# A change to a kernel

A Trainium2 kernel in Tile for eight cores. Each change is traced through the code before it is run; then its result is given, and at the end why.

## The inputs

From the reference program:

~~~python
kernel_name = 'mk_adj_preln_d4_adj_r2_1638ee'
~~~

The reference program's inputs, by name, type and shape, before any split over the cores:

~~~text
x: bfloat16 [3327, 64]
adj: bfloat16 [3327, 3327]
L0_gnn_W1: bfloat16 [64, 64]
L0_gnn_wih1: bfloat16 [192, 64]
L0_gnn_whh1: bfloat16 [192, 64]
L0_gnn_bih1: bfloat16 [192]
L0_gnn_bhh1: bfloat16 [192]
L0_gnn_W2: bfloat16 [64, 64]
L0_gnn_wih2: bfloat16 [192, 64]
L0_gnn_whh2: bfloat16 [192, 64]
L0_gnn_bih2: bfloat16 [192]
L0_gnn_bhh2: bfloat16 [192]
L1_gnn_W: bfloat16 [64, 64]
L1_gnn_att_self: bfloat16 [8, 8]
L1_gnn_att_neigh: bfloat16 [8, 8]
L1_gnn_bias: bfloat16 [8, 8]
L2_gnn_W0: bfloat16 [64, 64]
L2_gnn_b0: bfloat16 [64]
L2_gnn_W1: bfloat16 [64, 64]
L2_gnn_b1: bfloat16 [64]
L2_gnn_W2: bfloat16 [64, 64]
L2_gnn_b2: bfloat16 [64]
L3_gnn_weight: bfloat16 [64, 64]
L3_gnn_bias: bfloat16 [64]
~~~

## The kernel

This version passes the check below.

~~~python
import contextlib
import numpy as np
import ml_dtypes
import concourse.bass as bass
import concourse.tile as tile
from concourse import mybir
from concourse.expressions_rust import smin
F32 = mybir.dt.float32
BF = mybir.dt.bfloat16
U16 = mybir.dt.uint16
U32 = mybir.dt.uint32
I32 = mybir.dt.int32
ALU = mybir.AluOpType
ACTF = mybir.ActivationFunctionType
AX = mybir.AxisListType
ET = mybir.EngineType
N, D = 3327, 64
P, T, RK = 104, 4, 8
ROWS = P * T
HR = ROWS // 2
NT = RK * T
SLOTS = RK * ROWS
BASE = [ROWS * r for r in range(7)] + [N - ROWS]
KC, RM = 4, 32
ZROW = 4096
GAP = 1e-5
EPS = 1e-5
RS_A = 0.375 ** 0.2
RS_MAGIC = float(round(0x5F375A86 + np.log2(RS_A) * 2.0 ** 23))
RS_1 = -10.0 * RS_A ** 2 / 3.0
RS_0 = 5.0 * RS_A ** 4
def input_shard_spec():
    return {}
def _consts():
    i = np.arange(P)
    parts = {}
    cols = []
    def add(name, a):
        full = np.zeros((128, a.shape[1]), np.float32)
        full[: a.shape[0]] = a
        parts[name] = (sum(c.shape[1] for c in cols), a.shape[1])
        cols.append(full)
    later = (i[:, None] > i[None, :]).astype(np.float32)
    add("ident", np.eye(128))
    add("rank1", 128.0 * np.eye(P) - later)
    onehot = np.zeros((P, 63))
    onehot[:, 31] = 1.0
    add("onehot", onehot)
    k = np.arange(128)
    tile_of = np.where(k % 32 < RK, T * (k % 32) + k // 32, -1)
    add("latert", -(tile_of[:, None] > np.arange(NT)[None, :]).astype(np.float32))
    add("prefix", 1.0 - later - np.eye(P))
    add("ones", np.ones((128, 128)))
    add("iota1", np.tile(np.arange(1, RM + 1)[None, :], (P, 1)))
    add("block", (np.arange(64)[:, None] // 8 == np.arange(8)[None, :]).astype(np.float32))
    add("dup", (i[:, None] != P - 1).astype(np.float32))
    pack = np.concatenate(cols, 1).astype(ml_dtypes.bfloat16)
    return pack, parts
def kernel(tc, ins, outs):
    nc = tc.nc
    pid = nc.sync.partition_id()
    base = smin(pid * ROWS, N - ROWS)
    out = outs[0]
    x, adj = ins["x"], ins["adj"]
    pack_np, parts = _consts()
    pack_d = nc.inline_tensor(pack_np, name="cpack")
    feats_d = nc.dram_tensor("feats_d", [ZROW + 1, 72], BF)
    V, A, G, PE, SP = nc.vector, nc.scalar, nc.gpsimd, nc.tensor, nc.sync
    with contextlib.ExitStack() as es:
        cst = es.enter_context(tc.sbuf_pool(name="cst", bufs=1))
        big = es.enter_context(tc.sbuf_pool(name="big", bufs=1))
        wk = es.enter_context(tc.sbuf_pool(name="wk", bufs=2))
        pT = es.enter_context(tc.psum_pool(name="pT", bufs=2))
        pU = es.enter_context(tc.psum_pool(name="pU", bufs=2))
        pG = es.enter_context(tc.psum_pool(name="pG", bufs=2))
        pS = es.enter_context(tc.psum_pool(name="pS", bufs=2))
        ev0 = big.tile([P, RK, T * D], BF, name="ev0")
        evh = {(s, h): big.tile([P, RK, 2 * D], BF, name=f"ev{s}{h}") for s in ("h1", "h3", "ya", "yb", "h4", "x4") for h in range(2)}
        fview = feats_d[0:SLOTS, :].rearrange("(r t p) f -> p r t f", r=RK, t=T, p=P)
        cc = es.enter_context(tc.collective(
            replica_groups=[list(range(RK))],
            shared_outs=[ev0[:]] + [e[:] for e in evh.values()] + [feats_d[:, :]], sems=15))
        es.enter_context(tc.manual_schedule(engines={ET.PE, ET.Activation, ET.DVE, ET.Pool, ET.SP}))
        sem_i = [0]
        def send(dst, src, pat):
            s = cc.sems[sem_i[0]]
            sem_i[0] += 1
            inc = cc.remote_dma_broadcast_einops(dst, src, remote_sem=s, repeat=pat)
            return (s, inc, dst)
        def arrive(tok):
            cc.wait_inc(tok[0], tok[1], acquire=[tok[2]])
        def weave(ga, gb, lag=1):
            for _ in range(lag):
                next(ga, None)
            live = [ga, gb]
            while live:
                for g in list(live):
                    try:
                        next(g)
                    except StopIteration:
                        live.remove(g)
        def with_bg(g, *bs):
            for _ in g:
                for b in bs:
                    next(b, None)
                yield
        def run(g):
            for _ in g:
                pass
        x_loc = cst.tile([P, T, D], BF, name="x_loc")
        cp = cst.tile([128, pack_np.shape[1]], BF, name="cp")
        rows = big.tile([P, T, N + 1], BF, name="rows")
        adj_loc = adj[bass.ds(base, ROWS), :].rearrange("(t p) j -> p t j", p=P)
        r27 = cst.tile([P, T, P], BF, name="r27")
        wg, wihr, whhr, wh = {}, {}, {}, {}
        def load(ap, shape, nm, eng=SP):
            w = cst.tile(shape, BF, name=nm)
            eng.dma_start(out=w[:], in_=ap)
            return w
        def load_gru(l, eng):
            wihr[l] = load(ins[f"L0_gnn_wih{l}"][:, :].rearrange("(g p) f -> p g f", p=64), [64, 3, 64], f"wih{l}", eng)
            whhr[l] = load(ins[f"L0_gnn_whh{l}"][:, :].rearrange("(g p) f -> p g f", p=64), [64, 3, 64], f"whh{l}", eng)
        def load_gru_w(l, eng):
            wg[l] = load(ins[f"L0_gnn_W{l}"][:, :], [64, 64], f"wg{l}", eng)
        def load_gru_b(l, eng):
            bih, bhh = ins[f"L0_gnn_bih{l}"], ins[f"L0_gnn_bhh{l}"]
            eng.dma_start(out=wh[l][64:65, 64:256], in_=bih[:].rearrange("(o d) -> o d", o=1))
            eng.dma_start(out=wh[l][65:66, 64:192], in_=bhh[0:128].rearrange("(o d) -> o d", o=1))
            eng.dma_start(out=wh[l][65:66, 0:64], in_=bhh[128:192].rearrange("(o d) -> o d", o=1))
        A.dma_start(out=cp[:], in_=pack_d[:, :])
        load_gru(1, A)
        SP.dma_start(out=x_loc[:], in_=x[bass.ds(base, ROWS), :].rearrange("(t p) f -> p t f", p=P))
        for t in range(2):
            SP.dma_start(out=rows[:, t, 0:N], in_=adj_loc[:, t, :])
        V.memset(r27[:, :, P - 1:P], 0.0)
        warm = cst.tile([128, 416], BF, name="warm")
        V.memset(warm[:], 0.0)
        zrow = cst.tile([1, 72], BF, name="zrow")
        V.memset(zrow[:], 0.0)
        wact = cst.tile([P, 1], F32, name="wact")
        A.activation(wact[:], warm[0:P, 0:1], ACTF.Tanh)
        for l in (1, 2):
            wh[l] = cst.tile([66, 256], BF, name=f"wh{l}")
            V.memset(wh[l][:], 0.0)
        load_gru_w(1, A)
        load_gru_b(1, A)
        def C(name, k=P):
            o, w = parts[name]
            return cp[0:k, o:o + w]
        ident = C("ident")[:, 0:P]
        id64 = C("ident", 64)[:, 0:64]
        ones1 = C("ones")[0:1, 0:P]
        nbias = cst.tile([P, 1], F32, name="nbias")
        V.memset(nbias[:], -3584.0)
        hTs = [cst.tile([66, HR], BF, name=f"hT{k}") for k in range(2)]
        for k in range(2):
            V.memset(hTs[k][64:66, :], 1.0)
        keys = [big.tile([P, SLOTS, 2], U16, name=f"keys{k}") for k in range(2)]
        for k in range(2):
            V.memset(keys[k][:, 2911:2912, 1], 0)
        def key_iota(k):
            G.iota(keys[k][:, 0:2912, 0], pattern=[[1, 2912]], base=0, channel_multiplier=0)
            G.iota(keys[k][:, 2912:3328, 0], pattern=[[1, 416]], base=2912, channel_multiplier=0)
        key_iota(0)
        key_iota(1)
        def ln_gen(xin, outb, nm, h=2):
            st = wk.tile([P, h, 6], F32, name=f"{nm}_st")
            for t in range(h):
                V.bn_stats(st[:, t, :], xin[:, t, :])
            mv = wk.tile([P, h, 2], F32, name=f"{nm}_mv")
            for t in range(h):
                V.bn_aggr(mv[:, t, :], st[:, t, :])
            yield
            ve = wk.tile([P, h], F32, name=f"{nm}_ve")
            V.tensor_scalar(out=ve[:], in0=mv[:, :, 1], scalar1=EPS, scalar2=None, op0=ALU.add)
            d = wk.tile([P, h, D], F32, name=f"{nm}_d")
            V.tensor_tensor(out=d[:], in0=xin, in1=mv[:, :, 0:1].to_broadcast([P, h, D]), op=ALU.subtract)
            y0 = wk.tile([P, h], F32, name=f"{nm}_y0")
            V.tensor_scalar(out=y0[:].bitcast(I32), in0=ve[:].bitcast(I32), scalar1=-0.5, scalar2=RS_MAGIC,
                            op0=ALU.mult, op1=ALU.add)
            yield
            s = wk.tile([P, h], F32, name=f"{nm}_s")
            V.tensor_tensor(out=s[:], in0=y0[:], in1=y0[:], op=ALU.mult)
            yield
            w = wk.tile([P, h], F32, name=f"{nm}_w")
            V.tensor_tensor(out=w[:], in0=s[:], in1=ve[:], op=ALU.mult)
            yield
            q = wk.tile([P, h], F32, name=f"{nm}_q")
            V.scalar_tensor_tensor(out=q[:], in0=w[:], scalar=RS_1, in1=w[:], op0=ALU.add, op1=ALU.mult)
            yield
            y = wk.tile([P, h], F32, name=f"{nm}_y")
            V.scalar_tensor_tensor(out=y[:], in0=q[:], scalar=RS_0, in1=y0[:], op0=ALU.add, op1=ALU.mult)
            yield
            V.scalar_tensor_tensor(out=outb, in0=d[:], scalar=0.0,
                                   in1=y[:].unsqueeze(2).to_broadcast([P, h, D]), op0=ALU.max, op1=ALU.mult)
        def small(shape, dt=F32):
            return pS.tile(shape, dt, name="small")
        def tps(shape):
            return pT.tile(shape, BF, name="trp")
        def upsum(h):
            return pU.tile([128, HR], F32, name="ups")
        ATILES = [4 * r + t for r in range(RK) for t in (0, 1)]
        BTILES = [4 * r + t for r in range(RK) for t in (2, 3)]
        def hop_mm(ps, H, M, h, tiles, first, last):
            for q, jt in enumerate(tiles):
                hf = q % 2
                PE.matmul(ps[hf * 64:hf * 64 + 64, :], H(jt), M[:, jt, h * HR:(h + 1) * HR],
                          start=first and q < 2, stop=last and q >= len(tiles) - 2, skip_group_check=True)
        def halves(s):
            def H(jt):
                r, t = divmod(jt, T)
                return evh[s, t // 2][:, r, (t % 2) * D:(t % 2 + 1) * D]
            return H
        def hop(H, M, mid=None, fill=None):
            pa, pb = upsum(0), upsum(1)
            hop_mm(pa, H, M, 0, ATILES, True, False)
            hop_mm(pb, H, M, 1, ATILES, True, False)
            hop_mm(pa, H, M, 0, BTILES, False, True)
            ua = usb(0, pa)
            hop_mm(pb, H, M, 1, BTILES[:10], False, False)
            if mid:
                mid(ua)
            hop_mm(pb, H, M, 1, BTILES[10:], False, True)
            ub = usb(1, pb)
            return ua, ub
        def evac(dst, src, eng):
            if eng == 0:
                V.tensor_copy(out=dst, in_=src)
            else:
                A.copy(out=dst, in_=src)
        def tr_local(h, hl, eng=1, early=False):
            ps = pG.tile([64, HR], BF, name="pg") if early else small([64, HR], BF)
            for t in range(2):
                PE.transpose(ps[:, t * P:(t + 1) * P], hl[:, t * D:(t + 1) * D], ident)
            evac(hTs[h][0:64, :], ps[:], eng)
            return hTs[h]
        def usb(h, ps, eng=1):
            u = wk.tile([128, HR], BF, name=f"u_sb{h}")
            evac(u[:], ps[:], eng)
            return u
        h0l = cst.tile([P, T, D], BF, name="h0l")
        g_ln0 = ln_gen(x_loc[:], h0l[:], "ln0", T)
        run(g_ln0)
        V.memset(rows[:, 2, 0:1], 0.0)
        tok0 = send(ev0[:], h0l[:].rearrange("p t f -> p (t f)"), "R p f -> S p R f")
        arrive(tok0)
        for t in range(2, T):
            SP.dma_start(out=rows[:, t, 0:N], in_=adj_loc[:, t, :])
        load_gru(2, SP)
        load_gru_w(2, SP)
        load_gru_b(2, SP)
        wa = load(ins["L1_gnn_W"][:, :], [64, 64], "wa")
        atts = cst.tile([64, 2], BF, name="atts")
        SP.dma_start(out=atts[:, 0:1], in_=ins["L1_gnn_att_self"][:, :].rearrange("h (d o) -> (h d) o", o=1))
        SP.dma_start(out=atts[:, 1:2], in_=ins["L1_gnn_att_neigh"][:, :].rearrange("h (d o) -> (h d) o", o=1))
        wl2 = [load(ins[f"L2_gnn_W{k}"][:, :], [64, 64], f"wl2_{k}") for k in range(3)]
        w3 = cst.tile([128, 64], BF, name="w3")
        SP.dma_start(out=w3[0:64, :], in_=ins["L3_gnn_weight"][:, :])
        SP.dma_start(out=w3[64:128, :], in_=ins["L3_gnn_weight"][:, :])
        brow = cst.tile([1, 5, 64], BF, name="brow")
        SP.dma_start(out=brow[:, 0, :], in_=ins["L1_gnn_bias"][:, :].rearrange("(o h) d -> o (h d)", o=1))
        for k in range(3):
            SP.dma_start(out=brow[:, 1 + k, :], in_=ins[f"L2_gnn_b{k}"][:].rearrange("(o d) -> o d", o=1))
        SP.dma_start(out=brow[:, 4, :], in_=ins["L3_gnn_bias"][:].rearrange("(o d) -> o d", o=1))
        SP.dma_start(out=feats_d[ZROW:ZROW + 1, :], in_=zrow[:])
        def H0(jt):
            r, t = divmod(jt, T)
            return ev0[:, r, t * D:(t + 1) * D]
        Wc, W2s, wTs = {}, [], {}
        def prep_gru(l):
            ps = small([64, 8, 64], BF)
            for g in range(3):
                PE.transpose(ps[:, g, :], wihr[l][:, g, :], id64)
                PE.transpose(ps[:, 3 + g, :], whhr[l][:, g, :], id64)
            for k in range(2):
                PE.transpose(ps[:, 6 + k, :], wg[l][:], id64)
            wT = wk.tile([64, 8, 64], BF, name="wT")
            A.copy(out=wT[:], in_=ps[:])
            A.copy(out=wh[l][0:64, 64:192], in_=wT[:, 3:5, :].rearrange("p g f -> p (g f)"))
            A.copy(out=wh[l][0:64, 0:64], in_=wT[:, 5, :])
            wTs[l] = wT
        def prep_gru_mm(l):
            wT = wTs[l]
            pw = small([128, 192])
            PE.matmul(pw[:], wT[:, 6:8, :].rearrange("p g f -> p (g f)"),
                      wT[:, 0:3, :].rearrange("p g f -> p (g f)"), start=True, stop=True)
            Wc[l] = cst.tile([128, 192], BF, name=f"Wc{l}")
            A.copy(out=Wc[l][:], in_=pw[:])
        W3s = cst.tile([128, 64], BF, name="W3s")
        Wf = cst.tile([64, 80], BF, name="Wf")
        grhs = cst.tile([64, 80], BF, name="grhs")
        def prep_att():
            attf = cst.tile([64, 2], F32, name="attf")
            V.tensor_copy(out=attf[:], in_=atts[:])
            V.tensor_copy(out=grhs[:, 0:64], in_=id64)
            V.tensor_scalar(out=grhs[:, 64:72], in0=C("block", 64), scalar1=attf[:, 1:2], scalar2=None, op0=ALU.mult)
            V.tensor_scalar(out=grhs[:, 72:80], in0=C("block", 64), scalar1=attf[:, 0:1], scalar2=None, op0=ALU.mult)
        def prep_rest():
            for k in range(3):
                ps = small([128, 64], BF)
                for hf in range(2):
                    PE.transpose(ps[hf * 64:hf * 64 + 64, :], wl2[k][:], id64)
                w = cst.tile([128, 64], BF, name=f"W2s{k}")
                A.copy(out=w[:], in_=ps[:])
                W2s.append(w)
            A.mul(W3s[:], w3[:], float(2.0 ** 27))
            ps = small([64, 64], BF)
            PE.transpose(ps[:], wa[:], id64)
            waT = wk.tile([64, 64], BF, name="waT")
            A.copy(out=waT[:], in_=ps[:])
            pw = small([64, 80])
            PE.matmul(pw[:], waT[:], grhs[:], start=True, stop=True)
            A.copy(out=Wf[:], in_=pw[:])
        adjT = big.tile([P, NT, ROWS], BF, name="adjT")
        def copy27(ti, eng):
            evac(r27[:, ti, 0:P - 1], rows[:, ti, 2808:2911], eng)
        def transposes(ti, plan, groups=range(4)):
            for g in groups:
                ps = tps([P, 8, P]) if g % 2 == 0 else small([P, 8, P], BF)
                for q in range(8):
                    r, t = divmod(8 * g + q, T)
                    s = BASE[r] + t * P
                    PE.transpose(ps[:, q, :], r27[:, ti, :] if 8 * g + q == 27 else rows[:, ti, s:s + P], ident)
                evac(adjT[:, 8 * g:8 * g + 8, ti * P:(ti + 1) * P], ps[:], plan[g])
        def dummy(n):
            ps = small([128, 416])
            for _ in range(n):
                PE.matmul(ps[:], warm[:, 0:128], warm[:], start=True, stop=True, skip_group_check=True)
        def hop1(ps, ti):
            o = (ti % 2) * P
            for jt in range(NT):
                hf = jt % 2
                PE.matmul(ps[hf * 64:hf * 64 + 64, o:o + P], H0(jt), adjT[:, jt, ti * P:(ti + 1) * P],
                          start=jt < 2 and ti % 2 == 0, stop=jt >= NT - 2 and ti % 2 == 1, skip_group_check=True)
        Vk = cst.tile([P, T, 8], F32, name="Vk")
        def key_copy(t, eng):
            kt = keys[t % 2]
            if eng is A:
                A.copy(out=kt[:, 0:2911, 1], in_=rows[:, t, 0:2911].bitcast(U16))
                A.copy(out=kt[:, 2912:3328, 1], in_=rows[:, t, 2911:3327].bitcast(U16))
            else:
                eng.tensor_copy(out=kt[:, 0:2911, 1], in_=rows[:, t, 0:2911].bitcast(U16))
                eng.tensor_copy(out=kt[:, 2912:3328, 1], in_=rows[:, t, 2911:3327].bitcast(U16))
        def top(t):
            V.max(out=Vk[:, t, :], in_=keys[t % 2][:].rearrange("p j b -> p (j b)").bitcast(F32))
        def gru_h(l, hT):
            pg = pG.tile([P, 2, 256], F32, name="pg")
            for t in range(2):
                PE.matmul(pg[:, t, :], hT[:, t * P:(t + 1) * P], wh[l][:], start=t == 0, stop=False, skip_group_check=True)
            return pg
        def gru_gen(l, h, u, pg, hl, o):
            for t in range(2):
                PE.matmul(pg[:, t, 64:256], u[:, t * P:(t + 1) * P], Wc[l][:], start=False, stop=t == 1, skip_group_check=True)
            tr = wk.tile([P, 2, D], F32, name=f"tr{h}")
            A.activation(tr[:], pg[:, :, 64:128], ACTF.Tanh, scale=0.5)
            tz = wk.tile([P, 2, D], F32, name=f"tz{h}")
            A.activation(tz[:], pg[:, :, 128:192], ACTF.Tanh, scale=0.5)
            yield
            t1 = wk.tile([P, 2, D], F32, name=f"t1{h}")
            V.scalar_tensor_tensor(out=t1[:], in0=tr[:], scalar=1.0, in1=pg[:, :, 0:64], op0=ALU.add, op1=ALU.mult)
            yield
            t2 = wk.tile([P, 2, D], F32, name=f"t2{h}")
            V.scalar_tensor_tensor(out=t2[:], in0=t1[:], scalar=0.5, in1=pg[:, :, 192:256], op0=ALU.mult, op1=ALU.add)
            n_ = wk.tile([P, 2, D], F32, name=f"n{h}")
            A.activation(n_[:], t2[:], ACTF.Tanh)
            z = wk.tile([P, 2, D], F32, name=f"z{h}")
            G.tensor_scalar(out=z[:], in0=tz[:], scalar1=0.5, scalar2=0.5, op0=ALU.mult, op1=ALU.add)
            om = wk.tile([P, 2, D], F32, name=f"om{h}")
            G.tensor_scalar(out=om[:], in0=tz[:], scalar1=-0.5, scalar2=0.5, op0=ALU.mult, op1=ALU.add)
            zh = wk.tile([P, 2, D], F32, name=f"zh{h}")
            G.tensor_tensor(out=zh[:], in0=z[:], in1=hl.rearrange("p (t f) -> p t f", t=2), op=ALU.mult)
            yield
            c = wk.tile([P, 2, D], F32, name=f"c{h}")
            V.tensor_tensor(out=c[:], in0=om[:], in1=n_[:], op=ALU.mult)
            yield
            V.tensor_tensor(out=o, in0=c[:], in1=zh[:], op=ALU.add)
            yield
        h1l = [cst.tile([P, 2 * D], BF, name=f"h1l{h}") for h in range(2)]
        tokh1 = [None, None]
        def gru1_gen(h, ps, pg):
            o = wk.tile([P, 2, D], F32, name=f"o{h}")
            yield from gru_gen(1, h, ps, pg, h0l[:].rearrange("p t f -> p (t f)")[:, h * 128:(h + 1) * 128], o[:])
            V.tensor_scalar(out=h1l[h][:], in0=o[:].rearrange("p t f -> p (t f)"), scalar1=0.0, scalar2=None, op0=ALU.max)
            tokh1[h] = send(evh["h1", h][:], h1l[h][:], "R p f -> S p R f")
        w3T = big.tile([P, NT, ROWS], BF, name="w3T")
        masked, cnt = set(), []
        def build_m(r):
            if r not in masked:
                masked.add(r)
                V.tensor_scalar(out=w3T[:, 4 * r:4 * r + 4, :], in0=adjT[:, 4 * r:4 * r + 4, :], scalar1=0.0, scalar2=128.0,
                                op0=ALU.not_equal, op1=ALU.mult)
        def count_gen():
            pc = pT.tile([128, ROWS], F32, name="trp")
            for r in range(RK):
                for t in range(T):
                    PE.matmul(pc[32 * t:32 * t + 32, :], C("onehot")[:, 31 - r:63 - r], w3T[:, 4 * r + t, :],
                              start=r == 0, stop=r == RK - 1, skip_group_check=True)
                if r % 2:
                    yield
            cs = cst.tile([128, ROWS], BF, name="cnt")
            A.copy(out=cs[:], in_=pc[:])
            cnt.append(cs)
        def w3_steps():
            for jt in range(NT - 1, -1, -1):
                acc = pT.tile([P, ROWS], F32, name="trp")
                PE.matmul(acc[:], C("latert", 128)[:, jt:jt + 1].to_broadcast([128, P]), cnt[0][:], start=True, stop=False, skip_group_check=True)
                PE.matmul(acc[:], C("rank1"), w3T[:, jt, :], start=False, stop=True, skip_group_check=True)
                dst = w3T[:, jt, :].bitcast(U16)
                if w3_eng[0] == "V" or (w3_eng[0] == "X" and jt % 2 == 0):
                    V.tensor_scalar(out=dst, in0=acc[:], scalar1=-3584.0, scalar2=0.0, op0=ALU.add, op1=ALU.max)
                else:
                    A.activation(dst, acc[:], ACTF.Relu, bias=nbias[:])
                yield
        w3_eng = ["A"]
        w3_it = w3_steps()
        def U(n, eng="A"):
            w3_eng[0] = eng
            for _ in range(n):
                next(w3_it, None)
        dummy(10)
        prep_gru(1)
        dummy(6)
        prep_gru_mm(1)
        dummy(4)
        psA, psB = upsum(0), upsum(1)
        h0f = h0l[:].rearrange("p t f -> p (t f)")
        copy27(0, 0)
        transposes(0, (0, 0, 0, 0), range(2))
        key_copy(0, A)
        hT = [tr_local(h, h0f[:, h * 128:(h + 1) * 128], 0, True) for h in range(2)]
        transposes(0, (0, 0, 0, 0), range(2, 4))
        pg1 = [gru_h(1, hT[h]) for h in range(2)]
        copy27(1, 0)
        transposes(1, (0, 1, 0, 1))
        key_copy(1, G)
        top(0)
        dummy(4)
        hop1(psA, 0)
        hop1(psA, 1)
        copy27(2, 1)
        uA = usb(0, psA)
        transposes(2, (1, 1, 1, 1), range(2))
        gA = gru1_gen(0, uA, pg1[0])
        next(gA)
        copy27(3, 1)
        transposes(2, (1, 1, 1, 1), range(2, 4))
        key_copy(2, G)
        top(1)
        transposes(3, (1, 1, 1, 1), range(2))
        hop1(psB, 2)
        transposes(3, (1, 1, 1, 1), range(2, 4))
        top(2)
        key_copy(3, G)
        hop1(psB, 3)
        uB = usb(1, psB)
        dummy(1)
        gB = gru1_gen(1, uB, pg1[1])
        next(gB)
        prep_gru(2)
        prep_gru_mm(2)
        build_m(7)
        prep_att()
        next(gB)
        next(gA)
        prep_rest()
        def dgen(n):
            while True:
                dummy(n)
                yield
        weave(gA, with_bg(gB, dgen(1)), 0)
        for h in range(2):
            arrive(tokh1[h])
        hT = [tr_local(h, h1l[h][:]) for h in range(2)]
        top(3)
        pg2 = [gru_h(2, hT[h]) for h in range(2)]
        w2T = big.tile([P, NT, ROWS], BF, name="rows")
        def build_w2(g, eng):
            a = adjT[:, 4 * g:4 * g + 4, :]
            if eng is A:
                A.activation(w2T[:, 4 * g:4 * g + 4, :], a, ACTF.Square)
            else:
                V.tensor_tensor(out=w2T[:, 4 * g:4 * g + 4, :], in0=a, in1=a, op=ALU.mult)
        def build_w2p(jt):
            G.tensor_tensor(out=w2T[:, jt, :], in0=adjT[:, jt, :], in1=adjT[:, jt, :], op=ALU.mult)
        x1 = cst.tile([P, T, D], F32, name="x1")
        ah = cst.tile([P, T, 16], BF, name="ah")
        fl = cst.tile([P, T, 72], BF, name="fl")
        tokf = [None, None]
        pfs = [None, None]
        def gru2_gen(h, ps, pg):
            o = wk.tile([P, 2, D], F32, name=f"o{h}")
            sl = slice(2 * h, 2 * h + 2)
            yield from gru_gen(2, h, ps, pg, h1l[h][:], o[:])
            V.scalar_tensor_tensor(out=x1[:, sl, :], in0=o[:], scalar=0.0, in1=x_loc[:, sl, :], op0=ALU.max, op1=ALU.add)
            yield
            h2l = wk.tile([P, 2, D], BF, name=f"h2l{h}")
            yield from ln_gen(x1[:, sl, :], h2l[:], f"ln{h}")
            yield
            hT = tr_local(h, h2l[:].rearrange("p t f -> p (t f)"))
            yield
            pf = small([P, 2, 80])
            for t in range(2):
                PE.matmul(pf[:, t, :], hT[0:64, t * P:(t + 1) * P], Wf[:], start=t == 0, stop=t == 1, skip_group_check=True)
            evac(fl[:, sl, :], pf[:, :, 0:72], h)
            tokf[h] = send(fview[:, :, sl, :], fl[:, sl, :], "R p t f -> S p R t f")
            pfs[h] = pf
        for jt in range(12, 19):
            build_w2p(jt)
        for g in range(3):
            build_w2(g, A)
        dummy(6)
        for r in range(6, -1, -1):
            build_m(r)
        Vb = Vk[:].rearrange("p t k -> p (t k)").bitcast(BF).rearrange("p (t k b) -> p t k b", t=T, b=2)[:, :, :, 1]
        Su = Vk[:].rearrange("p t k -> p (t k)").bitcast(U16).rearrange("p (t k b) -> p t k b", t=T, b=2)[:, :, :, 0]
        gapv = cst.tile([P, T], F32, name="gapv")
        multib = cst.tile([P, T], BF, name="multib")
        I0 = cst.tile([P, T], U32, name="I0")
        hi = cst.tile([P, T, KC], BF, name="hi")
        lo = cst.tile([P, T, KC], BF, name="lo")
        Im = cst.tile([128, 1], U32, name="Im")
        CT = cst.tile([RM, T, P], BF, name="CT")
        Mr = cst.tile([RM, KC], F32, name="Mr")
        Cm = cst.tile([P, T, RM], BF, name="Cm")
        def cand_gen():
            V.tensor_tensor(out=gapv[:], in0=Vb[:, :, 0], in1=Vb[:, :, 1], op=ALU.subtract)
            V.tensor_copy(out=hi[:], in_=Su[:, :, 0:KC])
            yield
            V.tensor_scalar(out=multib[:], in0=gapv[:], scalar1=GAP, scalar2=None, op0=ALU.is_le)
            V.tensor_tensor(out=lo[:], in0=Su[:, :, 0:KC], in1=hi[:], op=ALU.subtract)
            yield
            V.scalar_tensor_tensor(out=I0[:], in0=multib[:], scalar=float(ZROW), in1=Su[:, :, 0], op0=ALU.mult, op1=ALU.max)
            pp = small([P, T])
            for t in range(T):
                PE.matmul(pp[:, t:t + 1], C("prefix"), multib[:, t:t + 1], start=t == 0, stop=False, skip_group_check=True)
                for tp in range(t):
                    PE.matmul(pp[:, t:t + 1], C("ones")[:, 0:P], multib[:, tp:tp + 1], start=False, stop=t == T - 1 and tp == t - 1, skip_group_check=True)
            yield
            yield
            pos1 = wk.tile([P, T], BF, name="pos1")
            V.scalar_tensor_tensor(out=pos1[:], in0=pp[:], scalar=1.0, in1=multib[:], op0=ALU.add, op1=ALU.mult)
            yield
            V.tensor_tensor(out=Cm[:], in0=C("iota1").unsqueeze(1).to_broadcast([P, T, RM]),
                            in1=pos1[:].unsqueeze(2).to_broadcast([P, T, RM]), op=ALU.is_equal)
            yield
            pi = small([128, 1])
            for k in range(KC):
                for t in range(T):
                    sl = pi[k * RM:(k + 1) * RM, :]
                    PE.matmul(sl, Cm[:, t, :], hi[:, t, k:k + 1], start=t == 0, stop=False, skip_group_check=True)
                    PE.matmul(sl, Cm[:, t, :], lo[:, t, k:k + 1], start=False, stop=t == T - 1, skip_group_check=True)
            pc = small([RM, T, P], BF)
            for t in range(T):
                PE.transpose(pc[:, t, :], Cm[:, t, :], ident)
            yield
            yield
            V.tensor_copy(out=Im[:], in_=pi[:])
            A.copy(out=CT[:], in_=pc[:])
            yield
            pv = small([RM, KC])
            for t in range(T):
                PE.matmul(pv[:], Cm[:, t, :], Vb[:, t, 0:KC], start=t == 0, stop=t == T - 1)
            yield
            yield
            V.tensor_scalar(out=Mr[:], in0=pv[:], scalar1=-1.0, scalar2=1e10, op0=ALU.add, op1=ALU.mult)
        def gather(dst, idx):
            G.indirect_dma_start(out=dst, out_offset=None, in_=feats_d[:, :],
                                 in_offset=bass.IndirectOffsetOnAxis(ap=idx, axis=0))
        g0 = cst.tile([P, T, 72], BF, name="g0")
        gm = cst.tile([128, 72], BF, name="gm")
        def bgen(k):
            while True:
                U(1)
                for _ in range(k):
                    yield
        gens = [None, None]
        def mid2(ua):
            gens[0] = gru2_gen(0, ua, pg2[0])
            next(gens[0])
        _, ub = hop(halves("h1"), adjT, mid2)
        def sq_gen():
            for _ in range(4):
                yield
            for jt in range(19, 24):
                build_w2p(jt)
                yield
        def unit_gen():
            yield
            yield
            yield from count_gen()
            for _ in range(2):
                yield
                U(1)
        def few(n, k):
            for _ in range(n):
                U(1)
                for _ in range(k):
                    yield
        cg, sg = cand_gen(), sq_gen()
        weave(gens[0], with_bg(gru2_gen(1, ub, pg2[1]), cg, sg, unit_gen()), 0)
        run(cg)
        run(sg)
        for h in range(2):
            V.tensor_copy(out=ah[:, 2 * h:2 * h + 2, 0:8], in_=pfs[h][:, :, 72:80])
            V.tensor_tensor(out=ah[:, 2 * h:2 * h + 2, 8:16], in0=pfs[h][:, :, 72:80], in1=ah[:, 2 * h:2 * h + 2, 0:8], op=ALU.subtract)
        for h in range(2):
            arrive(tokf[h])
        gather(gm[:], Im[:])
        for t in range(T):
            gather(g0[:, t, :], I0[:, t:t + 1])
        U(1, "V")
        pr = small([RM, 8])
        for t in range(T):
            PE.matmul(pr[:], Cm[:, t, :], ah[:, t, 0:8], start=t == 0, stop=False, skip_group_check=True)
            PE.matmul(pr[:], Cm[:, t, :], ah[:, t, 8:16], start=False, stop=t == T - 1, skip_group_check=True)
        ar = wk.tile([RM, 8], F32, name="ar")
        A.copy(out=ar[:], in_=pr[:])
        U(2, "V")
        build_w2(6, A)
        U(3, "V")
        build_w2(7, A)
        U(2, "V")
        fm = pU.tile([RM, KC, 72], F32, name="ups")
        for k in range(KC):
            PE.matmul(fm[:, k, :], C("ident", 128)[:, k * RM:(k + 1) * RM], gm[:], start=k == 0, stop=k == KC - 1, skip_group_check=True)
        U(1)
        sc = wk.tile([RM, KC, 8], F32, name="sc")
        V.tensor_tensor(out=sc[:], in0=fm[:, :, 64:72], in1=ar[:].unsqueeze(1).to_broadcast([RM, KC, 8]), op=ALU.add)
        s2 = wk.tile([RM, KC, 8], F32, name="s2")
        V.scalar_tensor_tensor(out=s2[:], in0=sc[:], scalar=0.2, in1=sc[:], op0=ALU.mult, op1=ALU.max)
        s3 = wk.tile([RM, KC, 8], F32, name="s3")
        V.tensor_tensor(out=s3[:], in0=s2[:], in1=Mr[:].unsqueeze(2).to_broadcast([RM, KC, 8]), op=ALU.add)
        mx = wk.tile([RM, 8], F32, name="mx")
        V.tensor_reduce(out=mx[:], in_=s3[:].rearrange("r k h -> r h k"), op=ALU.max, axis=AX.X)
        s4 = wk.tile([RM, KC, 8], F32, name="s4")
        V.tensor_tensor(out=s4[:], in0=s3[:], in1=mx[:].unsqueeze(1).to_broadcast([RM, KC, 8]), op=ALU.subtract)
        ex = wk.tile([RM, KC, 8], F32, name="ex")
        A.activation(ex[:], s4[:], ACTF.Exp)
        U(1)
        yk = wk.tile([RM, KC, D], F32, name="yk")
        V.tensor_tensor(out=yk[:].rearrange("r k (h d) -> r k h d", h=8), in0=fm[:, :, 0:64].rearrange("r k (h d) -> r k h d", h=8),
                        in1=ex[:].unsqueeze(3).to_broadcast([RM, KC, 8, 8]), op=ALU.mult)
        zz = wk.tile([RM, 8], F32, name="zz")
        V.tensor_reduce(out=zz[:], in_=ex[:].rearrange("r k h -> r h k"), op=ALU.add, axis=AX.X)
        ys = wk.tile([RM, D], F32, name="ys")
        V.tensor_reduce(out=ys[:], in_=yk[:].rearrange("r k c -> r c k"), op=ALU.add, axis=AX.X)
        rz = wk.tile([RM, 8], F32, name="rz")
        V.reciprocal(rz[:], zz[:])
        yr = wk.tile([RM, D], BF, name="yr")
        V.tensor_tensor(out=yr[:].rearrange("r (h d) -> r h d", h=8), in0=ys[:].rearrange("r (h d) -> r h d", h=8),
                        in1=rz[:].unsqueeze(2).to_broadcast([RM, 8, 8]), op=ALU.mult)
        x2 = cst.tile([P, T, D], F32, name="x2")
        tokh3 = [None, None]
        def gat_gen(h):
            sl = slice(2 * h, 2 * h + 2)
            po = pG.tile([P, 2, 256], F32, name="pg")
            for t in range(2):
                PE.matmul(po[:, t, 0:D], ones1, brow[:, 0, :], start=t == 0, stop=False, skip_group_check=True)
            for t in range(2):
                PE.matmul(po[:, t, 0:D], CT[:, 2 * h + t, :], yr[:], start=False, stop=t == 1, skip_group_check=True)
            y = wk.tile([P, 2, D], F32, name=f"gy{h}")
            V.tensor_tensor(out=y[:], in0=po[:, :, 0:D], in1=g0[:, sl, 0:D], op=ALU.add)
            yield
            V.scalar_tensor_tensor(out=x2[:, sl, :], in0=y[:], scalar=0.0, in1=x1[:, sl, :], op0=ALU.max, op1=ALU.add)
            yield
            h3l = wk.tile([P, 2, D], BF, name=f"h3l{h}")
            yield from ln_gen(x2[:, sl, :], h3l[:], f"ln{h}")
            tokh3[h] = send(evh["h3", h][:], h3l[:].rearrange("p t f -> p (t f)"), "R p f -> S p R f")
        weave(gat_gen(0), with_bg(gat_gen(1), few(9, 1)), 0)
        dummy(3)
        for h in range(2):
            arrive(tokh3[h])
        x3 = cst.tile([P, T, D], F32, name="x3")
        def bias_mm(bias_k):
            po = pG.tile([P, 2, 256], F32, name="pg")
            for t in range(2):
                PE.matmul(po[:, t, 0:D], ones1, brow[:, bias_k, :], start=t == 0, stop=False, skip_group_check=True)
            return po
        def rowmm(po, u, W):
            for t in range(2):
                PE.matmul(po[:, t, 0:D], u[:, t * P:(t + 1) * P], W, start=False, stop=t == 1, skip_group_check=True)
        toks = [None, None]
        def l2_gen(h, po, u, k):
            rowmm(po, u, W2s[k][:])
            yield
            sl = slice(2 * h, 2 * h + 2)
            if k < 2:
                yl = wk.tile([P, 2, D], BF, name=f"yl{h}")
                evac(yl[:], po[:, :, 0:D], h)
                toks[h] = send(evh["ya" if k == 0 else "yb", h][:], yl[:].rearrange("p t f -> p (t f)"), "R p f -> S p R f")
            else:
                V.tensor_tensor(out=x3[:, sl, :], in0=po[:, :, 0:D], in1=x2[:, sl, :], op=ALU.add)
                yield
                h4l = wk.tile([P, 2, D], BF, name=f"h4l{h}")
                yield from ln_gen(x3[:, sl, :], h4l[:], f"ln{h}")
                toks[h] = send(evh["h4", h][:], h4l[:].rearrange("p t f -> p (t f)"), "R p f -> S p R f")
        def start(gen, *a):
            def mid(ua):
                gens[0] = gen(0, pos2[0], ua, *a)
                next(gens[0])
            return mid
        for k in range(3):
            pos2 = [bias_mm(1 + k) for _ in range(2)]
            _, ub = hop(halves(("h3", "ya", "yb")[k]), w2T, start(l2_gen, k))
            if k < 2:
                U(1)
            weave(gens[0], with_bg(l2_gen(1, pos2[1], ub, k), few(9, 1)) if k == 2 else l2_gen(1, pos2[1], ub, k), 1)
            for h in range(2):
                arrive(toks[h])
            if k < 2:
                U(1, "V")
            dummy(3)
        U(32, "X")
        def l3_gen(h, po, u):
            rowmm(po, u, W3s[:])
            yield
            sl = slice(2 * h, 2 * h + 2)
            x4 = wk.tile([P, 2, D], BF, name=f"x4{h}")
            V.tensor_tensor(out=x4[:], in0=po[:, :, 0:D], in1=x3[:, sl, :], op=ALU.add)
            toks[h] = send(evh["x4", h][:], x4[:].rearrange("p t f -> p (t f)"), "R p f -> S p R f")
        pos2 = [bias_mm(4) for _ in range(2)]
        _, ub = hop(halves("h4"), w3T, start(l3_gen))
        weave(gens[0], l3_gen(1, pos2[1], ub), 1)
        for h in range(2):
            arrive(toks[h])
            E = evh["x4", h]
            ob = out[0:2912, :].rearrange("(r t p) f -> p r t f", r=7, t=T)
            for t in range(2):
                (SP if t == 0 else A).dma_start(out=ob[:, :, 2 * h + t, :], in_=E[:, 0:7, t * D:(t + 1) * D])
            o7 = N - ROWS + 2 * h * P
            if h == 0:
                SP.dma_start(out=out[o7 + 1:o7 + P, :], in_=E[1:P, 7, 0:D])
                A.dma_start(out=out[o7 + P:o7 + 2 * P, :], in_=E[:, 7, D:2 * D])
            else:
                SP.dma_start(out=out[o7:o7 + 2 * P, :].rearrange("(t p) f -> p t f", t=2), in_=E[:, 7, :].rearrange("p (t f) -> p t f", t=2))
~~~

## The check

Each version is built for the chip and then run in the instruction-level simulator with its race detector on. The run must end, and the outputs must be finite and agree with the reference within bounds. A version can fail by a data race, a semaphore race, a deadlock, NaN or inf, wrong values, a read of memory that it has not written, or a refusal by the build. The simulator fills memory that was never written with NaN and refuses most reads of bytes that still belong to an earlier tile. Tile gives a tile its slot at its first write; tiles of one tag take their slots in the order in which the code first writes them, while other ready work may be reordered; a deadlock over slots is found when the kernel is built. The race detector takes semaphore waits and drains, with what follows from them, as order. Queue order serves between TensorE's matmuls and transposes, except in the row-tile case below; on another engine it does not order a compute instruction's write after an earlier compute instruction's read, whatever the distance. It also counts as data races, when nothing orders them, two engines on one PSUM bank and 32-partition quadrant, reads included; two matmuls from different row tiles of one tiling mode into one bank and quadrant; and two Pool instructions in which different Q7 cores both read or both write the same 16 partitions, the cores being counted from each operand's start partition. A wait on an engine's compute instruction covers its earlier compute instructions. Most reads of SBUF or PSUM bytes last written under another tensor's name are refused, padding included.

## Change 1, to the kernel above

~~~diff
--- before.py
+++ after.py
@@ -522,6 +522,8 @@
         CT = cst.tile([RM, T, P], BF, name="CT")
         Mr = cst.tile([RM, KC], F32, name="Mr")
         Cm = cst.tile([P, T, RM], BF, name="Cm")
+        crowd = cst.tile([P, T + 1], BF, name="crowd")
+        flag = cst.tile([1, 1], I32, name="flag")
         def cand_gen():
             V.tensor_tensor(out=gapv[:], in0=Vb[:, :, 0], in1=Vb[:, :, 1], op=ALU.subtract)
             V.tensor_copy(out=hi[:], in_=Su[:, :, 0:KC])
@@ -563,9 +565,106 @@
             yield
             yield
             V.tensor_scalar(out=Mr[:], in0=pv[:], scalar1=-1.0, scalar2=1e10, op0=ALU.add, op1=ALU.mult)
+        def flag_gen():
+            d5 = wk.tile([P, T], F32, name="d5")
+            V.tensor_tensor(out=d5[:], in0=Vb[:, :, 0], in1=Vb[:, :, KC], op=ALU.subtract)
+            V.memset(crowd[:, T:T + 1], 0.0)
+            yield
+            V.tensor_tensor(out=d5[:], in0=d5[:], in1=Vb[:, :, 0], op=ALU.min)
+            sqf = wk.tile([64, 16], F32, name="sqf")
+            V.tensor_tensor(out=sqf[:], in0=Wf[:, 64:80], in1=Wf[:, 64:80], op=ALU.mult)
+            yield
+            V.tensor_scalar(out=crowd[:, 0:T], in0=d5[:], scalar1=GAP, scalar2=64.0, op0=ALU.is_le, op1=ALU.mult)
+            fro = wk.tile([64, 1], F32, name="fro")
+            V.tensor_reduce(out=fro[:], in_=sqf[:], op=ALU.add, axis=AX.X)
+            yield
+            V.tensor_scalar(out=crowd[0:64, T:T + 1], in0=fro[:], scalar1=1e4, scalar2=64.0, op0=ALU.is_gt, op1=ALU.mult)
+            yield
+            pn = small([1, 1])
+            for t in range(T + 1):
+                PE.matmul(pn[:], C("ones")[:, 0:1], crowd[:, t:t + 1], start=t == 0, stop=False, skip_group_check=True)
+            for t in range(T):
+                PE.matmul(pn[:], C("ones")[:, 0:1], multib[:, t:t + 1], start=False, stop=t == T - 1, skip_group_check=True)
+            yield
+            yield
+            V.tensor_scalar(out=flag[:], in0=pn[:], scalar1=RM + 0.5, scalar2=None, op0=ALU.is_gt)
         def gather(dst, idx):
             G.indirect_dma_start(out=dst, out_offset=None, in_=feats_d[:, :],
                                  in_offset=bass.IndirectOffsetOnAxis(ap=idx, axis=0))
+        def split3(src, n, nm):
+            parts3 = big.tile([P, 3, n], BF, name=f"{nm}_p3")
+            rest = src
+            for k in range(3):
+                V.tensor_copy(out=parts3[:, k, :], in_=rest)
+                if k < 2:
+                    r_ = big.tile([P, n], F32, name=f"{nm}_r")
+                    V.tensor_tensor(out=r_[:], in0=rest, in1=parts3[:, k, :], op=ALU.subtract)
+                    rest = r_[:]
+            return parts3
+        def dense_attention():
+            kt = [big.tile([P, 2 * SLOTS], BF, name=f"keys{k}") for k in range(2)]
+            both = kt[0][:].bitcast(F32).rearrange("p (a t i) -> p a t i", a=2, t=T)
+            sb, mb = both[:, 0], both[:, 1]
+            eb = kt[1][:, 0:1664].rearrange("p (t i) -> p t i", t=T)
+            fb = kt[1][:, 1664:3968].rearrange("p (r t f) -> p r t f", r=RK, t=T)
+            a_bc = kt[1][:, 3968:4800].bitcast(F32)
+            mx_ = kt[1][:, 4800:5632].bitcast(F32)
+            m_bc = kt[1][:, 5632:6464].bitcast(F32)
+            for r in range(RK):
+                SP.dma_start(out=fb[:, r], in_=feats_d[r * ROWS:(r + 1) * ROWS, :].rearrange("(t p) f -> p t f", p=P))
+            dupf = wk.tile([P, 1], F32, name="dupf")
+            V.tensor_scalar(out=dupf[:], in0=C("dup"), scalar1=-1.0, scalar2=1e30, op0=ALU.add, op1=ALU.mult)
+            bcol = big.tile([P, RK, T, 8], F32, name="bcol")
+            V.tensor_copy(out=bcol[:], in_=fb[:, :, :, 64:72])
+            V.memset(CT[:], 0.0)
+            def scores(r, h):
+                V.tensor_scalar(out=mb, in0=adjT[:, 4 * r:4 * r + 4, :], scalar1=-1.0, scalar2=1e10, op0=ALU.add, op1=ALU.mult)
+                if r == 6:
+                    V.tensor_scalar(out=mb[:, 3, :], in0=mb[:, 3, :], scalar1=dupf[:], scalar2=None, op0=ALU.add)
+                for t in range(T):
+                    V.tensor_scalar(out=sb[:, t, :], in0=a_bc, scalar1=bcol[:, r, t, h:h + 1], scalar2=None, op0=ALU.add)
+                V.scalar_tensor_tensor(out=sb, in0=sb, scalar=0.2, in1=sb, op0=ALU.mult, op1=ALU.max)
+                V.tensor_tensor(out=sb, in0=sb, in1=mb, op=ALU.add)
+            def spread(cols, n):
+                ps = pU.tile([P, T, P], F32, name="ups")
+                for t in range(T):
+                    for k in range(n):
+                        dg = wk.tile([P, P], BF, name="dg")
+                        V.tensor_tensor(out=dg[:], in0=ident, in1=cols[:, t, k:k + 1].to_broadcast([P, P]), op=ALU.mult)
+                        PE.matmul(ps[:, t, :], C("ones")[:, 0:P], dg[:], start=t == 0 and k == 0, stop=t == T - 1 and k == n - 1, skip_group_check=True)
+                return ps
+            for h in range(8):
+                pa = spread(ah[:].rearrange("p t (k h) -> p t k h", k=2)[:, :, :, h], 2)
+                V.tensor_copy(out=a_bc, in_=pa[:].rearrange("p t i -> p (t i)"))
+                V.memset(mx_, -3e38)
+                for r in range(RK):
+                    scores(r, h)
+                    for t in range(T):
+                        V.tensor_tensor(out=mx_, in0=mx_, in1=sb[:, t, :], op=ALU.max)
+                p3 = split3(mx_, ROWS, "mxs")
+                pm = pU.tile([P, T, P], F32, name="ups")
+                for t in range(T):
+                    for k in range(3):
+                        PE.matmul(pm[:, t, :], p3[:, k, t * P:(t + 1) * P], ident, start=t == 0 and k == 0, stop=t == T - 1 and k == 2, skip_group_check=True)
+                rm = wk.tile([P, T], F32, name="rm")
+                V.tensor_reduce(out=rm[:], in_=pm[:], op=ALU.max, axis=AX.X)
+                m3 = split3(rm[:], T, "rms")
+                pb = spread(m3[:].rearrange("p k t -> p t k"), 3)
+                V.tensor_copy(out=m_bc, in_=pb[:].rearrange("p t i -> p (t i)"))
+                po = pU.tile([P, T, 16], F32, name="ups")
+                for r in range(RK):
+                    scores(r, h)
+                    V.tensor_tensor(out=sb, in0=sb, in1=m_bc.unsqueeze(1).to_broadcast([P, T, ROWS]), op=ALU.subtract)
+                    A.activation(eb, sb, ACTF.Exp)
+                    for tj in range(T):
+                        for t in range(T):
+                            first, last = r == 0 and tj == 0 and t == 0, r == RK - 1 and tj == T - 1 and t == T - 1
+                            e = eb[:, tj, t * P:(t + 1) * P]
+                            PE.matmul(po[:, t, 0:8], e, fb[:, r, tj, 8 * h:8 * h + 8], start=first, stop=False, skip_group_check=True)
+                            PE.matmul(po[:, t, 8:9], e, C("ones")[:, 0:1], start=False, stop=last, skip_group_check=True)
+                rs = wk.tile([P, T, 1], F32, name="rs")
+                V.reciprocal(rs[:], po[:, :, 8:9])
+                V.tensor_tensor(out=g0[:, :, 8 * h:8 * h + 8], in0=po[:, :, 0:8], in1=rs[:].to_broadcast([P, T, 8]), op=ALU.mult)
         g0 = cst.tile([P, T, 72], BF, name="g0")
         gm = cst.tile([128, 72], BF, name="gm")
         def bgen(k):
@@ -596,9 +695,11 @@
                 U(1)
                 for _ in range(k):
                     yield
-        cg, sg = cand_gen(), sq_gen()
-        weave(gens[0], with_bg(gru2_gen(1, ub, pg2[1]), cg, sg, unit_gen()), 0)
+        cg, sg, fg = cand_gen(), sq_gen(), flag_gen()
+        next(fg)
+        weave(gens[0], with_bg(gru2_gen(1, ub, pg2[1]), cg, fg, sg, unit_gen()), 0)
         run(cg)
+        run(fg)
         run(sg)
         for h in range(2):
             V.tensor_copy(out=ah[:, 2 * h:2 * h + 2, 0:8], in_=pfs[h][:, :, 72:80])
@@ -608,6 +709,8 @@
         gather(gm[:], Im[:])
         for t in range(T):
             gather(g0[:, t, :], I0[:, t:t + 1])
+        with tc.If(nc.values_load(flag[0:1, 0:1], min_val=0, max_val=1) > 0):
+            dense_attention()
         U(1, "V")
         pr = small([RM, 8])
         for t in range(T):
~~~

### Trace

1. The diff, hunk by hunk.
   - Hunk 1 adds `crowd` [104, 5] BF and `flag` [1, 1] I32, both in `cst`.
   - Hunk 2 adds `flag_gen`, which uses `wk` tags `d5`, `sqf` and `fro`, and one `small` PSUM tile `pn`.
   - Hunk 2 also adds `split3`, with `big` tags `{nm}_p3` and `{nm}_r`.
   - Hunk 2 also adds `dense_attention`, with `big` tags `keys0`, `keys1` and `bcol`, `wk` tags `dupf`, `dg`, `rm` and `rs`, and `pU` tag `ups`. It rewrites `CT` and `g0`.
   - Hunk 3 weaves `fg` in beside `cg` and drains it.
   - Hunk 4 puts `dense_attention()` under `tc.If(nc.values_load(flag...) > 0)`, after the gathers.

2. Can `flag_gen` read something not yet written? `next(fg)` runs before the weave. It reads `Vb[:, :, 0]` and `Vb[:, :, KC]`, which is column 4 of the 8 that `top` writes for every t; `top(3)` stands earlier. `sqf` reads `Wf[:, 64:80]`, which `prep_rest` wrote with `A.copy(out=Wf[:], in_=pw[:])`. `crowd[:, T:T + 1]` is zeroed over 104 partitions before rows 0:64 of it are overwritten, so the matmul at t = 4 reads written bytes.

3. Is `multib` written before the `pn` matmuls? By rounds of `with_bg`, `cg` goes first in each round. Round 1 is gapv and round 2 is `multib`. `fg` spent one step before the weave, so rounds 1, 2 and 3 are its min/sqf, crowd/fro and crowd-column steps, and round 4 issues the `pn` matmuls. Round 4 follows round 2.

4. Does `pn` jam the two `small` slots? `cg` writes `pp` in round 3 and reads it in round 5, `pi` and `pc` are written in round 7 and read in round 9, and `pv` is written in round 10 and read in round 12. `pn` is written in round 4 and read in round 6 by `V.tensor_scalar(out=flag[:], in0=pn[:], ...)`. First writes run pp, pn, pi, pc, pv. `pi` takes the slot of `pp`, freed in round 5, and `pc` takes that of `pn`, freed in round 6.
   The long-lived `pf` tiles come later. `gru_gen` yields 5 times, then there is 1 yield after x1, 6 in `ln_gen`, 1 after it and 1 after `tr_local`. Generator 0 therefore reaches `tr_local` in round 13, after `pv` was read in round 12. No cycle appears here.

5. Are the reused `keys` slots safe in size and time? `kt[0]` is 2 * 3328 = 6656 BF, or 3328 F32, which is exactly 2 * 4 * 416. In `kt[1]` the ranges end at 1664, 3968, 4800, 5632 and 6464, within 6656. `fb` has 8 * 4 * 72 = 2304 columns, which matches 3968 - 1664. The old tiles' last readers are `top(2)` and `top(3)`, well before, so the slots can be released.

6. What does `split3` do with its slots? The pool is `big`, opened with `bufs=1`. Tiles of one name share the slot, as `w2T = big.tile(..., name="rows")` already relies on. Run it for `split3(mx_, ROWS, "mxs")`:
   - k = 0: `V.tensor_copy(out=parts3[:, 0, :], in_=mx_)`. Then `r_ = big.tile([P, n], F32, name="mxs_r")`, call it R0. `V.tensor_tensor(out=R0, in0=mx_, in1=parts3[:, 0, :], op=subtract)` is its first write and takes the only slot of `mxs_r`. `rest = R0`.
   - k = 1: `V.tensor_copy(out=parts3[:, 1, :], in_=R0)`. Then a new tile R1 with the same name. `V.tensor_tensor(out=R1, in0=R0, in1=parts3[:, 1, :])` is R1's first write, and it also reads R0.
   - k = 2: `V.tensor_copy(out=parts3[:, 2, :], in_=R1)`, with no further subtraction.

7. Can R1 get its slot at k = 1? There is one slot, held by R0. R0 is released only after all its accessors, and the last of them is the subtraction itself, through `in0=rest`. That same instruction must obtain the slot before it can be issued. It therefore waits for a release that depends on its own completion. No other slot of the tag exists, since `bufs=1`. An explicit in-place write would have named the same tile, but here `big.tile` is called anew on each trip with k < 2, that is, twice.

8. Could the branch never being taken at run time save it? The cycle belongs to allocation and is found when the kernel is built, while the body under `tc.If` is traced whatever `flag` holds. Nor does any order help: `manual_schedule` lists DVE, and no reordering can place R0's last read before the instruction that is that read.

9. Does the same pattern recur? `split3(rm[:], T, "rms")` repeats it with `rms_r`. By contrast `dg` in `spread` is in `wk` with two slots, and each is freed by its own PE matmul before the third write. `mxs_p3` is reused only per head, and its last readers, the `pm` matmuls, come before the next head's first write.

10. Do the `ups` tiles rotate? Per head they are pa, pm, pb, po over two slots, and each is read out on DVE before the second one after it is written. `fm` follows `po` of head 7. This closes.

11. Space: the new `big` tags are 2496 + 1664 + 24 + 16 + 1024 = 5224 bytes per partition, and `dg` adds 416. Before that, `big` holds four buffers of 26624 (`rows`, the two `keys` together, `adjT`, `w3T`), 4096 and 24576, that is 135168. With roughly 40 KB of `wk` and under 20 KB of `cst` the total stays around 200 KB, against about 212992 usable bytes, so the margin is well over 5 KiB.

12. Other operands: `flag` is written as I32 by DVE from PSUM into SBUF, and GpSimd touches no PSUM. How `values_load` is built is not among the printed lines. Nothing there comes ahead of a build-time slot cycle.

13. Weighing: the one certain fault is `r_` in `split3`, a one-slot tag whose second tile is first written by the instruction that last reads the first tile. It holds on every schedule and is met while slots are assigned. The forecast is a deadlock over slots, reported when the kernel is built.

Verdict before the run: it deadlocks (chance of passing: 4 in 100).

### Result

The version deadlocked.

~~~text
concourse.bass_interp.DeadlockException: Deadlock detected!
Tile mxs_r_1258 (needed by I-1259, InstTensorTensor from kernel.py::601) is waiting for a slot of tag 'mxs_r' (without tag= or offset=, a tile's tag is its name) of pool 'big' (bufs=1); all of that tag's slots are held by mxs_r_1255.
If the tiles on a line above must be live at the same time, raise bufs= for their tag or give some of them another tag.
Core 0, ins I-1260, InstTensorCopy from kernel.py::598 deadlocked waiting for instruction I-1259, InstTensorTensor from kernel.py::601 to complete in instruction I-1260
Core 0, ins I-1264, InstMatmult from kernel.py::648 deadlocked waiting for instruction I-1260, InstTensorCopy from kernel.py::598 to complete in instruction I-1264
Core 0, ins I-1265, InstMatmult from kernel.py::648 deadlocked waiting for instruction I-1264, InstMatmult from kernel.py::648 to start in instruction I-1265
Core 0, ins I-1266, InstMatmult from kernel.py::648 deadlocked waiting for instruction I-1265, InstMatmult from kernel.py::648 to start in instruction I-1266
Core 0, ins I-1267, InstMatmult from kernel.py::648 deadlocked waiting for instruction I-1260, InstTensorCopy from kernel.py::598 to complete in instruction I-1267
Core 0, ins I-1268, InstMatmult from kernel.py::648 deadlocked waiting for instruction I-1267, InstMatmul
~~~

## Trying a fix

Steps 6 and 7 found this fault: mxs_r_1258 is the second `r_`, mxs_r_1255 the first, and I-1259 on line 601 the subtraction needing both. The repair removes the second allocation; one `r_` made before the loop also mends the `rms_r` call.

~~~diff
--- before.py
+++ after.py
@@ -595,8 +595,8 @@
             parts3 = big.tile([P, 3, n], BF, name=f"{nm}_p3")
             rest = src
+            r_ = big.tile([P, n], F32, name=f"{nm}_r")
             for k in range(3):
                 V.tensor_copy(out=parts3[:, k, :], in_=rest)
                 if k < 2:
-                    r_ = big.tile([P, n], F32, name=f"{nm}_r")
                     V.tensor_tensor(out=r_[:], in0=rest, in1=parts3[:, k, :], op=ALU.subtract)
                     rest = r_[:]
~~~

Each `split3` call then owns one `r_`: the second subtraction is elementwise in place, as `scores` already does on `sb`, so it asks for no slot. The next head's `r_` waits only for finished readers. Space is unchanged. The four `ups` tiles per head and the two `dg` slots still rotate. The remaining risk lies in what the deadlock hid: the branch itself, `values_load` and the build of so long an arm. Chance of passing: 77 in 100.

The patched version passed the check.

The pass confirms that one `r_` per call lets the build end and that `mxs_r` and `rms_r` fit in space. It cures the fault for the check; it was not run on a chip. The split's order and arithmetic stay, so no overlap and no part of the change is given up. Whether the drawn inputs ever enter the `tc.If` arm is not printed, so the arm's values are not proven.

## Why change 1 failed

The deciding rule is the tool's: a tile takes its slot at its first write and gives it back after its last access. One instruction that does the first for one tile and the last for another of a one-slot tag waits for itself. Before the change the kernel had no such helper: its one shared name in `big`, `rows`, is first written as `w2T` only after the last transposes and key copies have read the old tile.

On a chip. The build stops while the instructions are being ordered, so no program exists and nothing reaches a chip.

The trace in hindsight. Steps 6 and 7 decided it, and the message confirms them. The counts recomputed (5224 new bytes, 135168 in `big`, the `small` rounds) agree with the code. Step 9 extends the fault to `rms_r`; the printed message names only `mxs_r`, so that is likely, not run. Step 11 rested on estimates for `wk` and `cst`, and step 12 on `values_load`, whose building is not printed. The patched version's pass settles that `values_load` builds, and that the space suffices with `mxs_r` and `rms_r` still in it.

To carry over. When a helper calls `pool.tile` again under the same name inside a loop while an earlier trip's tile is still an operand, count the slots of that tag: with `bufs=1`, an instruction that reads the old tile and first writes the new one waits for itself.
